# A change to a kernel

A Trainium2 kernel in raw Bass. Each change is traced through the code before it is run; then its result is given, and at the end why.

## The inputs

From the reference program:

~~~python
kernel_name = 'mk_seq_preln_d2_jaxref_r8_3d6d4e'
~~~

The reference program's inputs, by name, type and shape:

~~~text
L0_attn_x: float32 [1, 2048, 128]
L0_attn_w_qkv: float32 [384, 128]
L0_attn_w_proj: float32 [128, 128]
L0_attn_q_norm_w: float32 [8]
L0_attn_k_norm_w: float32 [8]
L0_ffn_w_freq_real: float32 [128, 128]
L0_ffn_w_freq_imag: float32 [128, 128]
L0_ffn_bias: float32 [128]
L1_attn_Wq: float32 [128, 128]
L1_attn_bq: float32 [128]
L1_attn_Wk: float32 [128, 128]
L1_attn_bk: float32 [128]
L1_attn_Wv: float32 [128, 128]
L1_attn_bv: float32 [128]
L1_attn_Wo: float32 [128, 128]
L1_attn_bo: float32 [128]
L1_attn_stdp: float32 [16]
L1_ffn_Wq: float32 [128, 2560]
L1_ffn_Wkv: float32 [128, 5120]
L1_ffn_Ws: float32 [128, 40]
L1_ffn_Wd: float32 [128, 40]
L1_ffn_Wo: float32 [64, 640]
~~~

## The kernel

This version passes the check below. Parts that the changes do not touch are left out, as marked.

~~~python
from contextlib import ExitStack
import numpy as np
import concourse.bass as bass
from concourse import mybir
F32 = mybir.dt.float32
F32R = mybir.dt.float32r
BF16 = mybir.dt.bfloat16
ALU = mybir.AluOpType
ACT = mybir.ActivationFunctionType
AX = mybir.AxisListType
P = 128
T = 2048
NT = T // P
D = 128
CH = 512
NC = T // CH
TPC = CH // P
H0, D0 = 16, 8
GH = 4
NG = H0 // GH
H1, E1, D1 = 8, 5, 64
TOP = 3
LN_EPS = 1e-5
RMS_EPS = 1e-6
NEG = -1e30
NP0, NP1 = 6, 5
NS = 2
NR = 2
LOW = -3e38
M1 = NT // 2
U1 = NC * M1
ACC = 6
RING0, RING1 = (4, 5, 7), (2, 3, 4, 5, 7)
# ... lines 34 to 36 left out
REST1 = (0.4, 0.55)
STAGE1 = (2.2, 3.0, 3.7)
MAX1 = 2.0
KEEP = {"pj": 28, "mix": 20, "lin": 14, "gates": 16, "end": 26}
def preparation0():
    out, late = [], None
    for g in range(NG):
        out += [(("stagek", g), 3), (("k", g, 0), 1), (("k", g, 1), 1)]
        if late:
            out.append((late, 1))
        out += [(("stageq", g), 3), (("q", g, 0), 1)]
        if g == 0:
            out += [(("rest", 0), 1), (("rest", 1), 1)]
        late = None
        for c in range(NC):
            if c + 1 < NC:
                out.append((("q", g, c + 1), 1))
            if c + 2 < NC:
                out.append((("k", g, c + 2), 1))
            items = []
            for i in range(TPC):
                for b in range(c + 1):
                    n = min(GH, TPC // (i + 1)) if b == c else 1
                    items += [(("max", g, c, i, b, h, n), 1) for h in range(0, GH, n)]
            if late:
                items.insert(5, (late, 1))
            out += items + [(("m", g, c), 0.5)]
            late = ("q2", g, c)
    return out + [(late, 1)]
# ... lines 66 to 80 left out
    at = lambda n: REST1[0] + REST1[1] * (n - TPC)
# ... lines 82 to 84 left out
        end = at(TPC * c + TPC - 1) + 0.2
        out += [(end + 1.2, hiq[c]), (end + 1.8, loq[c]), (end + 2.6, t[c][2])]
    return out
def preparation1():
    out = first_head()
    for h in range(H1):
        u = U1 * h
        first, last = PROJ1_SECOND if h == 1 else PROJ1
        start, step = u - U1 + first, (last - first) / NT
        if h:
            out += [(start - 1.6, ("w", h)), (start - 0.9, ("gate", h))]
            for n in range(NT):
                out += [(start + step * (n + j / 3), ("proj", h, n, j)) for j in range(3)]
            for c in range(NC):
                end = start + step * TPC * (c + 1)
                out += [(end + STAGE1[0], ("hik", h, c)), (end + STAGE1[0] + 0.01, ("hiq", h, c))]
                out += [(end + STAGE1[1], ("lok", h, c)), (end + STAGE1[1] + 0.01, ("loq", h, c))]
                out += [(end + STAGE1[2] + 0.3 * w, ("t", h, c, w)) for w in range(3)]
                if c % 2:
                    out.append((end + STAGE1[2] + 0.65, ("kd", h, c // 2)))
        for c in range(NC):
            if h == 0 and c == 0:
                continue
            end = u + M1 * c - MAX1
            start = end - M1 if c > 1 else u - MAX1 + 0.4 if c else u - U1 + last + STAGE1[2] + 0.9
            if h == 0 and c == 1:
                start, end = 5.0, end + 0.4
            if h == 0 and c == 2:
                start += 1.1
            pairs = [(h, TPC * c + i, p) for p in range(NC // 2) for i in range(TPC)]
            items = [("dif", *pairs[0])]
            for a, b in zip(pairs, pairs[1:] + [None]):
                items += [("dif", *b)] if b else []
                items.append(("max", *a))
            out += [(start + (end - start) * k / len(items), item) for k, item in enumerate(items)]
            out += [(end, ("m", h, c)), (end + 1.35, ("q2", h, c))]
    return sorted(out, key=lambda p: p[0])
def paced(preparation, units):
    places = {("q2", 0, c): MAX0[c] for c in range(NC)}
    places |= {("q2", g, NC - 1): units * g + MAX0[-1] for g in range(1, NG)}
    at, knots, costs = 0.0, [(0.0, -30.0)], []
    for step, cost in preparation:
        if step in places:
            knots.append((at, places[step]))
        costs.append(at)
        at += cost
    return [(float(np.interp(a, *zip(*knots))), step) for a, (step, _) in zip(costs, preparation)]
def merge(preparation, units, foreground):
    seq, i = [], 0
    for u in range(2 * units):
        while i < len(preparation) and preparation[i][0] < u / 2:
            seq.append(preparation[i][1])
            i += 1
        seq += foreground(u // 2, u % 2)
    assert i == len(preparation)
    return seq
class Ring:
    def __init__(self, banks, seq, by_dve, by_act):
        self.banks = banks
        self.turn, self.read, self.by_act, self.order = {}, {}, by_act, []
        counts = {True: 0, False: 0}
        for step in seq:
            if step[0] in by_dve + by_act:
                a = step[0] in by_act
                counts[a] += 1
                self.turn[step], self.read[step] = len(self.order), counts[a]
                self.order.append(step)
    def bank(self, step):
        return self.banks[self.turn[step] % len(self.banks)]
def build(nc, A):
    ctx = ExitStack()
    with ctx:
        def sem(name):
            return ctx.enter_context(nc.semaphore(name))
        def sbuf(stack, name, shape, dt=F32):
            return stack.enter_context(nc.sbuf_tensor(name, shape, dt))
        ps = ctx.enter_context(nc.psum_tensor("ps", [P, 8, CH], F32))
        x = sbuf(ctx, "x", [P, NT, D])
        ident = sbuf(ctx, "ident", [P, P])
# ... lines 164 to 174 left out
        sm = lambda name, shape, dt=F32: sbuf(small, name, shape, dt)
        wgate = sm("wgate", [P, 2, H1 * E1])
        wlin = sm("wlin", [P, 4, D])
        blin = sm("blin", [P, 3, D])
        bqcol = sm("bqcol", [P, 1])
        stdp = sm("stdp", [P, 3, H0])
        blockm = sm("blockm", [P, D])
        bd = sm("bd", [P, 2, D])
        bsum = sm("bsum", [P, H0])
        lden = sm("lden", [P, 2, TPC, H0])
        identr = sm("identr", [P, P], F32R)
        maskr = sm("maskr", [P, 2, P], F32R)
# ... lines 187 to 197 left out
        mix = s0("mix", [P, P])
# ... lines 199 to 217 left out
        xnT = s0("xnT", [P, T])
        linear = ExitStack()
        lt = sbuf(linear, "lt", [P, 2, 2, CH])
        aT = sbuf(linear, "aT", [P, T])
        a_n = sbuf(linear, "a_n", [P, NT, D])
# ... lines 223 to 225 left out
        qfT = sbuf(linear, "qfT", [P, T])
        kf = sbuf(linear, "kf", [P, NT, D])
        vf = sbuf(linear, "vf", [P, NT, D + 2])
# ... lines 229 to 275 left out
        s_load1 = sem("s_load1")
# ... lines 277 to 296 left out
        s_stagev = sem("s_stagev")
        s_turn0 = sem("s_turn0")
        s_read0d = sem("s_read0d")
        s_read0a = sem("s_read0a")
# ... lines 301 to 318 left out
        s_lin = sem("s_lin")
        s_lind = sem("s_lind")
        s_lina = sem("s_lina")
        s_lden = sem("s_lden")
        s_at = sem("s_at")
        s_aT = sem("s_aT")
        s_lq = sem("s_lq")
# ... lines 326 to 374 left out
        for c in range(NC):
# ... lines 376 to 380 left out
                if c == NC - 1 and kind in ("sd", "sd2"):
                    after0 += [(u + 2.0 + 1.6 * i, ("kv", b)) for b in ((0,) if kind == "sd" else (1, 2))]
            u += 1.8 + 1.6 * 9
            i = 3 * c
            for a, step in enumerate((("lin", i), ("lin", i + 1), ("ex", i), ("el", i), ("lin", i + 2), ("ex", i + 1),
                                      ("el", i + 1), ("ex", i + 2), ("el", i + 2))):
                after0.append((u + 0.8 * a, step))
            if c == NC - 1:
                after0.append((u + 3.3, ("keep", "lin")))
# ... lines 390 to 397 left out
        SEQ0 = merge(by_place(paced(preparation0(), 2 * N0) + after0), 2 * N0 * NG + 36, foreground0)
        NORM = {step: i for i, step in enumerate(
            [s for s in SEQ0 if s[0] in ("sd", "sd2")] + [("sd3", c) for c in range(NC)])}
        assert [s for s in SEQ0 if s[0] in ("pj", "mix")] == [
            ({"sd": "pj", "sd2": "mix"}[s[0]], s[1]) for s in NORM if s[0] != "sd3"]
        SEQ1 = merge(by_place(preparation1() + after1), U1 * H1 + 16, foreground1)
        ring0 = Ring(RING0, SEQ0, ("max", "F", "pj", "mix", "lin"), ("k", "q", "q2", "at", "lt", "lt2"))
        ring1 = Ring(RING1, SEQ1, ("proj", "max", "F", "y"), ("t", "dif", "q2", "zt"))
        PAIR1 = [step[1:] for step in SEQ1 if step[0] == "dif"]
        assert PAIR1 == [step[1:] for step in SEQ1 if step[0] == "max"]
        SLOT1 = {pair: i for i, pair in enumerate(PAIR1)}
        def wait_read(eng, ring, step):
            a, d = (s_read0a, s_read0d) if ring is ring0 else (s_read1a, s_read1d)
            eng.wait_ge(a if step[0] in ring.by_act else d, ring.read[step])
        def wait_turn(eng, ring, step):
            eng.wait_ge(s_turn0 if ring is ring0 else s_turn1, ring.turn[step] + 1)
        def diag(c, jt):
            return max(0, P * (jt - TPC * c))
        SUMS_DVE, SUMS_POOL = [], {}
        for step in SEQ1:
# ... lines 418 to 424 left out
        def wait_experts(eng, step):
            _, h, n, j = step
            if step in SUMS_DVE:
                eng.wait_ge(s_gaddv, SUMS_DVE.index(step) + 1)
            else:
                eng.wait_ge(s_gadd, SUMS_POOL[step if step in SUMS_POOL else ("proj", h, n, 2)])
        def wait_chunk_experts(eng, h, c, j):
            for n in (TPC * c + 2, TPC * c + 3):
                if n % 2 or ("proj", h, n, j) in SUMS_DVE:
                    wait_experts(eng, ("proj", h, n, j))
        def ranks(eng, order_after, hs, tiles):
            pairs = slice(2 * tiles.start, 2 * tiles.stop)
            rk = rank[:, pairs, hs, :]
            for r in range(1, E1):
                lo, hi = slice(0, E1 - r), slice(r, E1)
                b = beats[r][:, pairs, hs, :]
                order_after(eng.tensor_tensor(rk[:, :, :, lo], rk[:, :, :, lo], b, ALU.add))
                order_after(eng.tensor_tensor(rk[:, :, :, hi], rk[:, :, :, hi], b, ALU.subtract))
            return eng.tensor_scalar(topk[:].rearrange("p n a h e -> p (n a) h e")[:, pairs, hs, :], rk, TOP - 0.5, None,
                                     ALU.is_lt)
        first, rest = slice(0, GH), slice(GH, H0)
        def heads(i, hs):
            n = hs.stop - hs.start
            hh = slice(H0 * i + hs.start, H0 * i + hs.stop)
            a = qkv[:, :, 0:2 * D].rearrange("p n (h d) -> p n h d", d=D0)[:, :, hh, :]
            w = normw[:, i, :].unsqueeze(1).unsqueeze(1).to_broadcast([P, NT, n, D0])
            cos, sin = (rope[:, :, r, :].unsqueeze(2).to_broadcast([P, NT, n, D0 // 2]) for r in range(2))
            return a, ms[:, :, hh], tmp[:, :, hh, :], w, cos, sin
# ... lines 453 to 473 left out
        def by_expert(queue, eng, mc, i):
            h, c = mc // NC, mc % NC
            if i < TPC:
                n = TPC * c + i
                eng.tensor_tensor(onm[:, i] if h else z[:, n], on[:, i, :].unsqueeze(1).to_broadcast([P, E1, D1]),
                                  topk[:, n, 0, h, :].unsqueeze(2).to_broadcast([P, E1, D1]),
                                  ALU.mult).then_inc(s_onm, 1)
            if i and h:
                n = TPC * c + i - 1
                queue.wait_ge(s_onm, TPC * mc + i)
                eng.tensor_tensor(z[:, n], z[:, n], onm[:, i - 1], ALU.add).then_inc(s_z, 1)
# ... lines 485 to 527 left out
        def _(pe):
            def transpose_tiles(src, ready, count):
                for c in range(NC):
                    pe.wait_ge(ready, count(c))
                    for i in range(TPC):
                        n = TPC * c + i
                        mm = pe.transpose(ps[:, c, P * i:P * (i + 1)], src[:, n, :], ident[:])
                    mm.then_inc(s_tp, 1)
            pe.wait_ge(s_load, 16 * 12)
            transpose_tiles(xn, s_xn, lambda c: c + 1)
            for n in range(NT):
# ... lines 539 to 541 left out
                pe.matmul(ps[:, 4 + n % 4, 0:3 * D], xnT[:, P * n:P * (n + 1)], wqkv[:],
                          start=True, stop=True).then_inc(s_qkv, 1)
            pe.wait_ge(s_qkvev, NT)
            pe.wait_ge(s_const, 1)
            pe.matmul(ps[:, 0, 0:P], wfreq[:, 0, :], dft[:, 0, :], start=True, stop=False)
            pe.matmul(ps[:, 0, 0:P], wfreq[:, 1, :], dft[:, 1, :], start=False, stop=True)
            pe.matmul(ps[:, 1, 0:P], wfreq[:, 1, :], dft[:, 0, :], start=True, stop=False)
            pe.matmul(ps[:, 1, 0:P], wfreq[:, 0, :], ndft[:], start=False, stop=True).then_inc(s_mixw, 1)
            pe.wait_ge(s_mixc, 1)
            pe.matmul(ps[:, 2, 0:P], ab[:, 0, :], dft[:, 0, :], start=True, stop=False)
            pe.matmul(ps[:, 2, 0:P], ab[:, 1, :], ndft[:], start=False, stop=True).then_inc(s_mixw, 1)
            pe.wait_ge(s_mixc, 2)
            def take(ring, step):
                turn = ring.turn[step]
                if turn >= len(ring.banks):
                    wait_read(pe, ring, ring.order[turn - len(ring.banks)])
                return ring.bank(step)
            def chunk_transposes(ring, step, src, rows=P):
                b = take(ring, step)
                for i in range(TPC):
                    mm = pe.transpose(ps[0:rows, b, P * i:P * (i + 1)], src(i), ident[:])
                return mm
            def keep_clock(bank, kind):
                for _ in range(KEEP[kind]):
                    pe.transpose(ps[:, bank, 0:P], ident[:], ident[:])
            def key_values(c):
                pe.wait_ge(s_exp, 2 * N0 * NG)
                pe.wait_ge(s_lind, 3 * (c + 1))
                for n in range(TPC * c, TPC * (c + 1)):
                    mm = pe.matmul(ps[:, 0, 0:D + 2], kf[:, n, :], vf[:, n, :], start=n == 0, stop=n == NT - 1)
                return mm
            for step in SEQ0:
                kind = step[0]
                if kind == "k":
                    _, g, c = step
                    pe.wait_ge(s_stagek, g + 1)
                    chunk_transposes(ring0, step, lambda i: stagek[:, TPC * c + i, :, :].rearrange(
                        "p h r -> p (h r)")).then_inc(s_turn0, 1)
                elif kind in ("q", "q2"):
                    _, g, c = step
# ... lines 582 to 584 left out
                    chunk_transposes(ring0, step, lambda i: stageq[:, TPC * c + i, :, :].rearrange(
                        "p h r -> p (h r)")).then_inc(s_turn0, 1)
                elif kind == "max":
                    _, g, c, i, b, h, n = step
# ... lines 589 to 597 left out
                    if n > 1:
                        mm = pe.matmul(ps[:, bank, 0:w * n].rearrange("p (a k) -> p a k", a=n)[:, :, w - P:w], identr[:],
                                       maskr[:, 0, :].unsqueeze(1).to_broadcast([P, n, P]),
                                       start=False, stop=True, skip_group_check=True)
                    mm.then_inc(s_turn0, 1)
                elif kind == "S":
                    u = step[1]
# ... lines 605 to 618 left out
                elif kind == "V":
                    k = step[1]
                    g, (c, jt) = k // N0, STEPS0[k % N0]
                    off = diag(c, jt)
                    pe.wait_ge(s_stagev, g + 1)
                    pe.wait_ge(s_exp, 2 * k + 2)
                    if jt == 0 and g * NC + c:
# ... lines 626 to 632 left out
                elif kind == "F":
# ... lines 634 to 636 left out
                    chunk_transposes(ring0, step,
                                     lambda i: oT[:, m % 2, P * i:P * (i + 1)]).then_inc(s_turn0, 1)
                elif kind in ("at", "lt", "lt2"):
                    c = step[1]
                    if kind == "at":
                        wait_read(pe, ring0, ("F", NG - 1, c))
                    else:
                        pe.wait_ge(s_xn, NC + NORM["sd" if kind == "lt" else "sd2", c] + 1)
                    chunk_transposes(ring0, step, lambda i: xn[:, TPC * c + i, :]).then_inc(s_turn0, 1)
                elif kind == "lin":
                    i = step[1]
                    b = take(ring0, step)
                    wait_read(pe, ring0, ("lt2", i // 3))
                    pe.wait_ge(s_load1, 16 * 16)
                    if i % 3 == 0:
                        mm = pe.matmul(ps[:, b, :], wlin[:, 0, :], xnT[:, CH * (i // 3):CH * (i // 3 + 1)],
                                       start=True, stop=True)
                    else:
                        for a in range(2):
                            n = TPC * (i // 3) + 2 * (i % 3 - 1) + a
                            mm = pe.matmul(ps[:, b, 2 * D * a:2 * D * (a + 1)], xnT[:, P * n:P * (n + 1)],
                                           wlin[:, 1:3, :].rearrange("p a d -> p (a d)"), start=True, stop=True)
                    mm.then_inc(s_turn0, 1)
                elif kind == "kv":
                    key_values(step[1])
                elif kind == "keep":
                    keep_clock(1, step[1])
                elif kind in ("pj", "mix"):
                    c = step[1]
                    b = take(ring0, step)
                    wait_read(pe, ring0, ("at" if kind == "pj" else "lt", c))
                    for i in range(TPC):
                        n = TPC * c + i
                        mm = pe.matmul(ps[:, b, P * i:P * (i + 1)], xnT[:, P * n:P * (n + 1)],
                                       (wproj if kind == "pj" else mix)[:], start=True, stop=True)
                    mm.then_inc(s_turn0, 1)
            items = 3 * NC
            key_values(NC - 1).then_inc(s_lin, 1)
            pe.wait_ge(s_lind, items + 1)
            def numerators(c):
                if c >= 1:
                    pe.wait_ge(s_lden, c)
                for i in range(TPC):
                    n = TPC * c + i
                    pe.matmul(ps[:, c, P * i:P * (i + 1)], qfT[:, P * n:P * (n + 1)], bd[:, 0, :],
                              start=True, stop=True)
                    mm = pe.matmul(ps[:, 5, H0 * i:H0 * (i + 1)], qfT[:, P * n:P * (n + 1)], bsum[:],
                                   start=True, stop=True)
                mm.then_inc(s_lin, 1)
            def output(c):
                pe.wait_ge(s_lind, items + 2 + c)
                for i in range(TPC):
                    mm = pe.transpose(ps[:, c, P * i:P * (i + 1)], a_n[:, TPC * c + i, :], ident[:])
                mm.then_inc(s_at, 1)
                pe.wait_ge(s_aT, c + 1)
                if c >= 2:
                    pe.wait_ge(s_res, c - 1)
                for i in range(TPC):
                    n = TPC * c + i
                    mm = pe.matmul(ps[:, 6 + c % 2, P * i:P * (i + 1)], aT[:, P * n:P * (n + 1)], wlin[:, 3, :],
                                   start=True, stop=True)
                mm.then_inc(s_pj, 1)
            def transposes3(c):
                pe.wait_ge(s_xn, NC + NORM["sd3", c] + 1)
                for i in range(TPC):
                    mm = pe.transpose(ps[:, c, P * i:P * (i + 1)], xn[:, TPC * c + i, :], ident[:])
                mm.then_inc(s_tp, 1)
            def logits(c):
                pe.wait_ge(s_xnT, NC + c + 1)
                for i in range(TPC):
                    n = TPC * c + i
                    mm = pe.matmul(ps[:, 4 + c, 80 * i:80 * (i + 1)], xnT[:, P * n:P * (n + 1)],
                                   wgate[:, :, :].rearrange("p a f -> p (a f)"), start=True, stop=True)
                mm.then_inc(s_g1, 1)
# ... lines 711 to 715 left out
                if c >= 3:
                    transposes3(c - 3)
            logits(0)
            transposes3(2)
            logits(1)
            logits(2)
            transposes3(3)
            logits(3)
            pe.wait_ge(s_g2, NC)
            for step in SEQ1:
                kind = step[0]
                if kind == "proj":
# ... lines 728 to 733 left out
                    pe.matmul(o, xh[:, t], wl[:, j, :], start=False, stop=False)
                    pe.matmul(o, xl[:, t], wh[:, j, :], start=False, stop=True).then_inc(s_turn1, 1)
                elif kind == "t":
                    _, h, c, w = step
# ... lines 738 to 740 left out
                elif kind in ("dif", "max"):
# ... lines 742 to 750 left out
                    pe.matmul(ps[:, bank, :], q1T[h % 2][:, P * it:P * (it + 1)], keys,
                              start=True, stop=True).then_inc(s_turn1, 1)
                elif kind == "q2":
                    _, h, c = step
# ... lines 755 to 820 left out
        def _(act):
# ... lines 822 to 840 left out
            for step in SEQ0:
                kind = step[0]
                if kind in ("k", "q", "q2"):
# ... lines 844 to 848 left out
                    if kind == "k":
                        if g == 1:
                            act.wait_ge(s_pconst, 2)
                        for h in range(GH):
                            rows = slice(32 * h, 32 * h + 32)
                            ins = nc.scalar.activation(kM[g % 2][rows, h, CH * c:CH * (c + 1)], ps[rows, b, :],
                                                       ACT.Copy)
                        ins.then_inc(s_read0a, 1)
                    else:
                        nc.scalar.activation(qT[:, g % 2, CH * c:CH * (c + 1)], ps[:, b, :],
                                             ACT.Copy).then_inc(s_read0a, 1)
                elif kind == "S":
                    u = step[1]
# ... lines 862 to 868 left out
                elif kind == "O":
# ... lines 870 to 872 left out
                    if m >= 2:
                        wait_turn(act, ring0, ("F", (m - 2) // NC, (m - 2) % NC))
                    nc.scalar.activation(oT[:, m % 2, :], ps[:, ACC, :], ACT.Copy).then_inc(s_oT, 1)
                elif step == ("rest", 0):
                    act.wait_ge(s_ms, 2)
                    nc.scalar.activation(msg[:, :, :, GH:], msg[:, :, :, GH:], ACT.Sqrt, bias=eps[:, 1:2],
                                         scale=1.0 / D0).then_inc(s_rms, 1)
                elif kind in ("at", "lt", "lt2"):
                    c = step[1]
                    wait_turn(act, ring0, step)
                    nc.scalar.activation(xnT[:, CH * c:CH * (c + 1)], ps[:, ring0.bank(step), :],
                                         ACT.Copy).then_inc(s_read0a, 1)
                elif step == ("pj", NC - 1):
                    for i in range(2):
                        ins = nc.scalar.activation(k2T[i][D1:D1 + 1, :], ones[D1:D1 + 1, :].to_broadcast([1, T]), ACT.Copy)
                    ins.then_inc(s_row1, 1)
                elif kind == "ex":
                    i = step[1]
                    if i % 3 == 0:
                        wait_read(act, ring0, ("lin", i))
                    else:
                        act.wait_ge(s_lq, i - i // 3)
                    w = 2 * D if i % 3 else CH
                    nc.scalar.activation(lt[:, i % 2, 0, 0:w], lt[:, i % 2, 0, 0:w], ACT.Exp).then_inc(s_lina, 1)
            def cast_weights(h):
                act.wait_ge(s_w, 48 * (h + 1))
                for j in range(3):
                    if h:
                        wait_turn(act, ring1, ("proj", h - 1, NT - 1, j))
                    nc.scalar.activation(wh[:, j, :], wraw[:, j, :], ACT.Copy).then_inc(s_whi, 1)
            cast_weights(0)
            def tokens(c):
                act.wait_ge(s_tp, NC + c + 1)
                q = slice(CH * c, CH * (c + 1))
                nc.scalar.activation(xh[:, q], ps[:, c, :], ACT.Copy)
                nc.scalar.activation(xnT[:, q], ps[:, c, :], ACT.Copy).then_inc(s_xnT, 1)
            for c in range(NC + 1):
                if c < NC:
                    act.wait_ge(s_at, c + 1)
                    nc.scalar.activation(aT[:, CH * c:CH * (c + 1)], ps[:, c, :], ACT.Copy).then_inc(s_aT, 1)
                if c >= 3:
                    tokens(c - 3)
            def gate_exponents(c):
                act.wait_ge(s_g1, c + 1)
                nc.scalar.activation(gate[:, TPC * c:TPC * (c + 1)].rearrange("p n a h e -> p (n a h e)"),
                                     ps[:, 4 + c, 0:80 * TPC], ACT.Exp, scale=-1.0).then_inc(s_g2, 1)
            gate_exponents(0)
            tokens(2)
# ... lines 921 to 924 left out
            for step in SEQ1:
# ... lines 926 to 928 left out
                elif kind == "hik":
# ... lines 930 to 933 left out
                    nc.scalar.activation(sk1[:].rearrange("p n (a d) -> p n a d", a=2).bitcast(F32R),
                                         h_qk[:, 1, TPC * c:TPC * (c + 1), :].unsqueeze(2).to_broadcast([P, TPC, 2, D1]),
                                         ACT.Copy).then_inc(s_hik, 1)
                elif kind == "hiq":
                    _, h, c = step
# ... lines 939 to 941 left out
                    nc.scalar.activation(sq1[:, :, 0:D1].bitcast(F32R), h_qk[:, 0, TPC * c:TPC * (c + 1), :],
                                         ACT.Copy).then_inc(s_hiq, 1)
                elif kind == "t":
                    _, h, c, w = step
# ... lines 946 to 990 left out
        def _(dve):
            v = nc.vector
            order = [0]
            def link(ins):
                order[0] += 1
                ins.then_inc(s_dve, 1)
                dve.wait_ge(s_dve, order[0])
            def statistics(first, count):
                for n in range(first, first + count):
                    ins = v.bn_stats(stats[:, n, :], x[:, n, :])
                link(ins)
                for n in range(first, first + count):
                    ins = v.bn_aggr(meanvar[:, n, :], stats[:, n, :])
                ins.then_inc(s_mv, 1)
            def norm(first, count):
                for n in range(first, first + count):
                    ins = v.tensor_scalar(xn[:, n, :], x[:, n, :], meanvar[:, n, 0:1], rstd[:, n:n + 1],
                                          ALU.subtract, ALU.mult)
                    if n % TPC == TPC - 1:
                        ins.then_inc(s_xn, 1)
# ... lines 1011 to 1024 left out
            def squares(hs):
                for i in range(2):
                    a, _, t, _, _, _ = heads(i, hs)
                    ins = v.tensor_tensor(t, a, a, ALU.mult)
                link(ins)
                for i in range(2):
                    _, m, t, _, _, _ = heads(i, hs)
                    ins = v.tensor_reduce(m, t, AX.X, ALU.add)
                ins.then_inc(s_ms, 1)
# ... lines 1034 to 1041 left out
            for step in SEQ0:
# ... lines 1043 to 1071 left out
                elif kind == "max":
# ... lines 1073 to 1079 left out
                    else:
                        v.tensor_reduce(mxp[:, i, h:h + n, b], sc.rearrange("p (h k) -> p h k", h=n),
                                        AX.X, ALU.max).then_inc(s_read0d, 1)
                    last = step
                elif kind == "m":
                    _, g, c = step
                    wait_read(dve, ring0, last)
                    if g or c:
                        dve.wait_ge(s_m, NC * g + c)
                    link(v.tensor_reduce(mx[:], mxp[:, :, :, 0:c + 1], AX.X, ALU.max))
                    v.tensor_scalar(stageq[:, TPC * c:TPC * (c + 1), :, 24:25].bitcast(F32R), mx[:].unsqueeze(3),
                                    -1.0, None, ALU.mult).then_inc(s_m, 1)
                elif kind == "F":
                    _, g, c = step
# ... lines 1094 to 1099 left out
                    v.tensor_tensor(dst, o[:, :, :, 0:D0], rden[:].unsqueeze(3).to_broadcast([P, TPC, GH, D0]),
                                    ALU.mult).then_inc(s_read0d, 1)
                elif kind in ("pj", "mix"):
                    c = step[1]
# ... lines 1104 to 1107 left out
                    v.tensor_tensor(xc, ps[:, ring0.bank(step), :].rearrange("p (n d) -> p n d", n=TPC), xc,
                                    ALU.add).then_inc(s_read0d, 1)
                    wait_read(dve, ring0, step)
                    statistics(TPC * c, TPC)
                elif kind in ("ln", "ln2"):
                    c = step[1]
                    wait_read(dve, ring0, ("at" if kind == "ln" else "lt", c))
                    dve.wait_ge(s_rstd, NORM["sd" + kind[2:], c] + 1)
                    norm(TPC * c, TPC)
                elif kind == "lin":
                    i = step[1]
                    wait_turn(dve, ring0, step)
                    if i == 0:
                        dve.wait_ge(s_stagev, NG)
                        dve.wait_ge(s_sc, 2 * N0 * (NG - 1))
                        dve.wait_ge(s_load1, 16 * 16)
                        v.memset(vf[:, :, D:D + 1], 1.0)
                        v.memset(vf[:, :, D + 1:D + 2], 0.0)
                    if i >= 2:
                        dve.wait_ge(s_lind, i - 1)
                    b = ring0.bank(step)
                    if i % 3 == 0:
                        v.tensor_scalar(lt[:, i % 2, 0, :], ps[:, b, :], bqcol[:, 0:1], 0.0, ALU.add, ALU.min)
                        v.tensor_scalar(lt[:, i % 2, 1, :], ps[:, b, :], bqcol[:, 0:1], 0.0, ALU.add,
                                        ALU.max).then_inc(s_read0d, 1)
                        continue
                    n = TPC * (i // 3) + 2 * (i % 3 - 1)
                    kv = ps[:, b, :].rearrange("p (n a d) -> p n a d", n=2, a=2)
                    z0, z1 = (lt[:, i % 2, a, 0:2 * D].rearrange("p (n d) -> p n d", n=2) for a in range(2))
                    bk, bv = (blin[:, a, :].unsqueeze(1).to_broadcast([P, 2, D]) for a in range(2))
                    v.tensor_tensor(z1, kv[:, :, 0, :], bk, ALU.add)
                    v.tensor_tensor(vf[:, n:n + 2, 0:D], kv[:, :, 1, :], bv, ALU.add).then_inc(s_read0d, 1)
                    wait_read(dve, ring0, step)
                    link(v.tensor_scalar(z0, z1, 0.0, None, ALU.min))
                    v.tensor_scalar(z1, z1, 0.0, None, ALU.max).then_inc(s_lq, 1)
                elif kind == "el":
                    i = step[1]
                    dve.wait_ge(s_lina, i + 2)
                    if i % 3 == 0:
                        wait_read(dve, ring0, ("lin", i))
                        c = i // 3
                        out, z0, z1 = qfT[:, CH * c:CH * (c + 1)], lt[:, i % 2, 0, :], lt[:, i % 2, 1, :]
                    else:
                        dve.wait_ge(s_lq, i - i // 3)
                        n = TPC * (i // 3) + 2 * (i % 3 - 1)
                        out = kf[:, n:n + 2, :]
                        z0, z1 = (lt[:, i % 2, a, 0:2 * D].rearrange("p (n d) -> p n d", n=2) for a in range(2))
                    v.tensor_tensor(out, z0, z1, ALU.add).then_inc(s_lind, 1)
            link(v.tensor_scalar(stdp[:, 1, :], stdp[:, 1, :], 1.0, None, ALU.add))
            link(v.reciprocal(stdp[:, 2, :], stdp[:, 1, :]))
            link(v.tensor_tensor(bd[:, 1, :].rearrange("p (h d) -> p h d", d=D0),
                                 blockm[:].rearrange("p (h d) -> p h d", d=D0),
                                 stdp[:, 2, :].unsqueeze(2).to_broadcast([P, H0, D0]), ALU.mult))
            items = 3 * NC
            dve.wait_ge(s_lin, 1)
            v.tensor_tensor(bd[:, 0, :], ps[:, 0, 0:D], bd[:, 1, :], ALU.mult)
            v.tensor_scalar(bsum[:], blockm[:].rearrange("p (h d) -> p h d", d=D0)[:, :, 0], ps[:, 0, D:D + 1], None,
                            ALU.mult).then_inc(s_lind, 1)
            dve.wait_ge(s_lind, items + 1)
            def quotients(c):
                dve.wait_ge(s_lin, 2 + c)
                ld = lden[:, c % 2]
                v.tensor_scalar(ld, ps[:, 5, 0:TPC * H0].rearrange("p (n h) -> p n h", n=TPC), 1e-6, None,
                                ALU.add).then_inc(s_lden, 1)
                dve.wait_ge(s_lden, c + 1)
                link(v.reciprocal(ld, ld))
                v.tensor_tensor(a_n[:, TPC * c:TPC * (c + 1), :].rearrange("p n (h d) -> p n h d", d=D0),
                                ps[:, c, :].rearrange("p (n h d) -> p n h d", n=TPC, h=H0),
                                ld.unsqueeze(3).to_broadcast([P, TPC, H0, D0]), ALU.mult).then_inc(s_lind, 1)
            def residual(c):
                dve.wait_ge(s_pj, c + 1)
                dve.wait_ge(s_bo, c + 1)
                xc = x[:, TPC * c:TPC * (c + 1), :]
                ins = v.tensor_tensor(xc, ps[:, 6 + c % 2, :].rearrange("p (n d) -> p n d", n=TPC), xc, ALU.add)
                ins.then_inc(s_res, 1)
                dve.wait_ge(s_res, c + 1)
                statistics(TPC * c, TPC)
# ... lines 1185 to 1193 left out
            norm(TPC * (NC - 1), TPC)
            def gates(h, tiles):
                cols = gate[:, tiles, :, h, :]
                link(v.reciprocal(cols, cols))
                link(v.tensor_tensor(cols, cols, topk[:, tiles, :, h, :], ALU.mult))
            def sum_experts(step):
                _, h, n, j = step
                wait_read(dve, ring1, step)
                v.tensor_reduce(h_qk[:, j, n, :], gt[:, n % 2, j].rearrange("p e d -> p d e"), AX.X,
                                ALU.add).then_inc(s_gaddv, 1)
            def beaten(hs, tiles):
                link(v.tensor_scalar(gate[:, tiles, :, hs, :], gate[:, tiles, :, hs, :], 1.0, None, ALU.add))
                pairs = slice(2 * tiles.start, 2 * tiles.stop)
                g = gate[:].rearrange("p n a h e -> p (n a) h e")[:, pairs, hs, :]
                for r in range(1, E1):
                    ins = v.tensor_tensor(beats[r][:, pairs, hs, :], g[:, :, :, r:E1], g[:, :, :, 0:E1 - r], ALU.is_lt)
                return ins
# ... lines 1211 to 1306 left out
            def link(ins):
                order[0] += 1
                ins.then_inc(s_pool, 1)
                pool.wait_ge(s_pool, order[0])
# ... lines 1311 to 1319 left out
            def deviation(step):
                tiles = slice(TPC * step[1], TPC * (step[1] + 1))
                pool.wait_ge(s_mv, 2 + NORM[step])
                link(g_.tensor_scalar(rstd[:, tiles], meanvar[:, tiles, 1], LN_EPS, None, ALU.add))
                g_.tensor_tensor(rstd[:, tiles], rstd[:, tiles], power[:], ALU.pow).then_inc(s_rstd, 1)
# ... lines 1325 to 1355 left out
            def split_weights(h):
                for j in range(3):
                    pool.wait_ge(s_whi, 3 * h + j + 1)
                    g_.tensor_tensor(wl[:, j, :], wraw[:, j, :], wh[:, j, :].bitcast(F32),
                                     ALU.subtract).then_inc(s_wh, 1)
# ... lines 1361 to 1420 left out
_INPUTS = {
# ... lines 1422 to 1426 left out
_TRANSPOSED = {"wqkvT": "L0_attn_w_qkv", "wprojT": "L0_attn_w_proj", "lWq": "L1_attn_Wq", "lWk": "L1_attn_Wk",
# ... lines 1428 to 1442 left out
def kernel(**inputs):
# ... lines 1444 to 1452 left out
    aps = {k: nc.dram_tensor(f"in_{k}", a.shape, mybir.dt.from_np(a.dtype), kind="ExternalInput").ap()
           for k, a in arrays.items()}
    aps["out"] = nc.dram_tensor("out_0", (T, D), F32, kind="ExternalOutput").ap()
# ... lines 1456 to 1459 left out
~~~

## The check

Each version is built for the chip and then run in the instruction-level simulator with its race detector on. The run must end, and the outputs must be finite and agree with the reference within bounds. A version can fail by a data race, a semaphore race, a deadlock, NaN or inf, wrong values, a read of memory that it has not written, or a refusal by the build. The simulator fills memory that was never written with NaN and refuses most reads of bytes that still belong to an earlier tile. The race detector takes semaphore waits and drains, with what follows from them, as order. Queue order serves between TensorE's matmuls and transposes, except in the row-tile case below; on another engine it does not order a compute instruction's write after an earlier compute instruction's read, whatever the distance. It also counts as data races, when nothing orders them, two engines on one PSUM bank and 32-partition quadrant, reads included; two matmuls from different row tiles of one tiling mode into one bank and quadrant; and two Pool instructions in which different Q7 cores both read or both write the same 16 partitions, the cores being counted from each operand's start partition. A wait on an engine's compute instruction covers its earlier compute instructions. Most reads of SBUF or PSUM bytes last written under another tensor's name are refused, padding included.

## Change 1, to the kernel above

~~~diff
--- before.py
+++ after.py
@@ -37,7 +37,7 @@
 REST1 = (0.4, 0.55)
 STAGE1 = (2.2, 3.0, 3.7)
 MAX1 = 2.0
-KEEP = {"pj": 28, "mix": 20, "lin": 14, "gates": 16, "end": 26}
+KEEP = {"pj": 28, "mix": 20, "lin": 14, "norm2": 8, "norm3": 6, "gates": 16, "end": 18}
 def preparation0():
     out, late = [], None
     for g in range(NG):
@@ -179,8 +179,7 @@
         bqcol = sm("bqcol", [P, 1])
         stdp = sm("stdp", [P, 3, H0])
         blockm = sm("blockm", [P, D])
-        bd = sm("bd", [P, 2, D])
-        bsum = sm("bsum", [P, H0])
+        bd = sm("bd", [P, 2, H0, D0 + 1])
         lden = sm("lden", [P, 2, TPC, H0])
         identr = sm("identr", [P, P], F32R)
         maskr = sm("maskr", [P, 2, P], F32R)
@@ -319,7 +318,6 @@
         s_lin = sem("s_lin")
         s_lind = sem("s_lind")
         s_lina = sem("s_lina")
-        s_lden = sem("s_lden")
         s_at = sem("s_at")
         s_aT = sem("s_aT")
         s_lq = sem("s_lq")
@@ -381,9 +379,10 @@
                 if c == NC - 1 and kind in ("sd", "sd2"):
                     after0 += [(u + 2.0 + 1.6 * i, ("kv", b)) for b in ((0,) if kind == "sd" else (1, 2))]
             u += 1.8 + 1.6 * 9
-            i = 3 * c
-            for a, step in enumerate((("lin", i), ("lin", i + 1), ("ex", i), ("el", i), ("lin", i + 2), ("ex", i + 1),
-                                      ("el", i + 1), ("ex", i + 2), ("el", i + 2))):
+            parts = ((("linq", c), ("lin", c, 1), ("el", c, 0), ("lin", c, 2), ("ex", c, 1), ("el", c, 1), ("ex", c, 2),
+                      ("el", c, 2)) if c < NC - 1 else
+                     (("lin", c, 1), ("lin", c, 2), ("el", c, 1), ("linq", c), ("el", c, 2), ("el", c, 0)))
+            for a, step in enumerate(parts):
                 after0.append((u + 0.8 * a, step))
             if c == NC - 1:
                 after0.append((u + 3.3, ("keep", "lin")))
@@ -401,7 +400,7 @@
         assert [s for s in SEQ0 if s[0] in ("pj", "mix")] == [
             ({"sd": "pj", "sd2": "mix"}[s[0]], s[1]) for s in NORM if s[0] != "sd3"]
         SEQ1 = merge(by_place(preparation1() + after1), U1 * H1 + 16, foreground1)
-        ring0 = Ring(RING0, SEQ0, ("max", "F", "pj", "mix", "lin"), ("k", "q", "q2", "at", "lt", "lt2"))
+        ring0 = Ring(RING0, SEQ0, ("max", "F", "pj", "mix", "lin"), ("k", "q", "q2", "at", "lt", "lt2", "linq"))
         ring1 = Ring(RING1, SEQ1, ("proj", "max", "F", "y"), ("t", "dif", "q2", "zt"))
         PAIR1 = [step[1:] for step in SEQ1 if step[0] == "dif"]
         assert PAIR1 == [step[1:] for step in SEQ1 if step[0] == "max"]
@@ -411,6 +410,8 @@
             eng.wait_ge(a if step[0] in ring.by_act else d, ring.read[step])
         def wait_turn(eng, ring, step):
             eng.wait_ge(s_turn0 if ring is ring0 else s_turn1, ring.turn[step] + 1)
+        def place(c, part):
+            return 3 * c + (part if c < NC - 1 else (part - 1) % 3)
         def diag(c, jt):
             return max(0, P * (jt - TPC * c))
         SUMS_DVE, SUMS_POOL = [], {}
@@ -566,8 +567,11 @@
                     pe.transpose(ps[:, bank, 0:P], ident[:], ident[:])
             def key_values(c):
                 pe.wait_ge(s_exp, 2 * N0 * NG)
-                pe.wait_ge(s_lind, 3 * (c + 1))
+                if c < NC - 1:
+                    pe.wait_ge(s_lind, 3 * (c + 1))
                 for n in range(TPC * c, TPC * (c + 1)):
+                    if c == NC - 1 and n % 2 == 0:
+                        pe.wait_ge(s_lind, place(c, 1 + n % TPC // 2) + 1)
                     mm = pe.matmul(ps[:, 0, 0:D + 2], kf[:, n, :], vf[:, n, :], start=n == 0, stop=n == NT - 1)
                 return mm
             for step in SEQ0:
@@ -643,19 +647,29 @@
                     else:
                         pe.wait_ge(s_xn, NC + NORM["sd" if kind == "lt" else "sd2", c] + 1)
                     chunk_transposes(ring0, step, lambda i: xn[:, TPC * c + i, :]).then_inc(s_turn0, 1)
+                elif kind == "linq":
+                    c = step[1]
+                    b = take(ring0, step)
+                    wait_read(pe, ring0, ("lt2", c))
+                    pe.wait_ge(s_load1, 16 * 16)
+                    pe.matmul(ps[:, b, :], wlin[:, 0, :], xnT[:, CH * c:CH * (c + 1)],
+                              start=True, stop=True).then_inc(s_turn0, 1)
                 elif kind == "lin":
-                    i = step[1]
+                    _, c, part = step
                     b = take(ring0, step)
-                    wait_read(pe, ring0, ("lt2", i // 3))
                     pe.wait_ge(s_load1, 16 * 16)
-                    if i % 3 == 0:
-                        mm = pe.matmul(ps[:, b, :], wlin[:, 0, :], xnT[:, CH * (i // 3):CH * (i // 3 + 1)],
-                                       start=True, stop=True)
-                    else:
+                    last = c == NC - 1
+                    out = [ps[:, b, 2 * D * a:2 * D * (a + 1)] for a in range(2)]
+                    if last:
                         for a in range(2):
-                            n = TPC * (i // 3) + 2 * (i % 3 - 1) + a
-                            mm = pe.matmul(ps[:, b, 2 * D * a:2 * D * (a + 1)], xnT[:, P * n:P * (n + 1)],
-                                           wlin[:, 1:3, :].rearrange("p a d -> p (a d)"), start=True, stop=True)
+                            pe.matmul(out[a], ident[:], blin[:, 0:2, :].rearrange("p a d -> p (a d)"),
+                                      start=a == 0, stop=False, skip_group_check=True)
+                    wait_read(pe, ring0, ("lt2", c))
+                    for a in range(2):
+                        n = TPC * c + 2 * (part - 1) + a
+                        mm = pe.matmul(out[a], xnT[:, P * n:P * (n + 1)],
+                                       wlin[:, 1:3, :].rearrange("p a d -> p (a d)"), start=not last, stop=True,
+                                       skip_group_check=last)
                     mm.then_inc(s_turn0, 1)
                 elif kind == "kv":
                     key_values(step[1])
@@ -674,19 +688,16 @@
             key_values(NC - 1).then_inc(s_lin, 1)
             pe.wait_ge(s_lind, items + 1)
             def numerators(c):
-                if c >= 1:
-                    pe.wait_ge(s_lden, c)
+                w = H0 * (D0 + 1)
                 for i in range(TPC):
                     n = TPC * c + i
-                    pe.matmul(ps[:, c, P * i:P * (i + 1)], qfT[:, P * n:P * (n + 1)], bd[:, 0, :],
-                              start=True, stop=True)
-                    mm = pe.matmul(ps[:, 5, H0 * i:H0 * (i + 1)], qfT[:, P * n:P * (n + 1)], bsum[:],
-                                   start=True, stop=True)
+                    mm = pe.matmul(ps[:, 2 * (c % 2) + i // 2, w * (i % 2):w * (i % 2 + 1)], qfT[:, P * n:P * (n + 1)],
+                                   bd[:, 0].rearrange("p h r -> p (h r)"), start=True, stop=True)
                 mm.then_inc(s_lin, 1)
             def output(c):
                 pe.wait_ge(s_lind, items + 2 + c)
                 for i in range(TPC):
-                    mm = pe.transpose(ps[:, c, P * i:P * (i + 1)], a_n[:, TPC * c + i, :], ident[:])
+                    mm = pe.transpose(ps[:, 4 + c % 2, P * i:P * (i + 1)], a_n[:, TPC * c + i, :], ident[:])
                 mm.then_inc(s_at, 1)
                 pe.wait_ge(s_aT, c + 1)
                 if c >= 2:
@@ -716,8 +727,10 @@
                 if c >= 3:
                     transposes3(c - 3)
             logits(0)
+            keep_clock(3, "norm2")
             transposes3(2)
             logits(1)
+            keep_clock(3, "norm3")
             logits(2)
             transposes3(3)
             logits(3)
@@ -886,14 +899,34 @@
                     for i in range(2):
                         ins = nc.scalar.activation(k2T[i][D1:D1 + 1, :], ones[D1:D1 + 1, :].to_broadcast([1, T]), ACT.Copy)
                     ins.then_inc(s_row1, 1)
+                elif kind == "linq":
+                    c = step[1]
+                    i = place(c, 0)
+                    wait_turn(act, ring0, step)
+                    if c == 0:
+                        act.wait_ge(s_stagev, NG)
+                        act.wait_ge(s_load1, 16 * 16)
+                    else:
+                        act.wait_ge(s_lind, i - 1)
+                    b = ring0.bank(step)
+                    nc.scalar.activation(lt[:, i % 2, 0, :], ps[:, b, :], ACT.Exp, bias=bqcol[:, 0:1]).then_inc(s_lina, 1)
+                    nc.scalar.activation(lt[:, i % 2, 1, :], ps[:, b, :], ACT.Relu,
+                                         bias=bqcol[:, 0:1]).then_inc(s_read0a, 1)
+                elif kind == "lin" and step[1] == NC - 1:
+                    _, c, part = step
+                    i = place(c, part)
+                    wait_turn(act, ring0, step)
+                    act.wait_ge(s_lind, i - 1)
+                    keys = ps[:, ring0.bank(step), :].rearrange("p (n a d) -> p n a d", n=2, a=2)[:, :, 0, :]
+                    z0, z1 = (lt[:, i % 2, a, 0:2 * D].rearrange("p (n d) -> p n d", n=2) for a in range(2))
+                    nc.scalar.activation(z0, keys, ACT.Exp)
+                    nc.scalar.activation(z1, keys, ACT.Relu).then_inc(s_lina, 1)
                 elif kind == "ex":
-                    i = step[1]
-                    if i % 3 == 0:
-                        wait_read(act, ring0, ("lin", i))
-                    else:
-                        act.wait_ge(s_lq, i - i // 3)
-                    w = 2 * D if i % 3 else CH
-                    nc.scalar.activation(lt[:, i % 2, 0, 0:w], lt[:, i % 2, 0, 0:w], ACT.Exp).then_inc(s_lina, 1)
+                    _, c, part = step
+                    i = place(c, part)
+                    act.wait_ge(s_lq, 2 * c + part)
+                    nc.scalar.activation(lt[:, i % 2, 0, 0:2 * D], lt[:, i % 2, 0, 0:2 * D],
+                                         ACT.Exp).then_inc(s_lina, 1)
             def cast_weights(h):
                 act.wait_ge(s_w, 48 * (h + 1))
                 for j in range(3):
@@ -909,7 +942,7 @@
             for c in range(NC + 1):
                 if c < NC:
                     act.wait_ge(s_at, c + 1)
-                    nc.scalar.activation(aT[:, CH * c:CH * (c + 1)], ps[:, c, :], ACT.Copy).then_inc(s_aT, 1)
+                    nc.scalar.activation(aT[:, CH * c:CH * (c + 1)], ps[:, 4 + c % 2, :], ACT.Copy).then_inc(s_aT, 1)
                 if c >= 3:
                     tokens(c - 3)
             def gate_exponents(c):
@@ -1115,24 +1148,23 @@
                     dve.wait_ge(s_rstd, NORM["sd" + kind[2:], c] + 1)
                     norm(TPC * c, TPC)
                 elif kind == "lin":
-                    i = step[1]
+                    _, c, part = step
+                    i = place(c, part)
                     wait_turn(dve, ring0, step)
-                    if i == 0:
+                    if i == 1:
                         dve.wait_ge(s_stagev, NG)
                         dve.wait_ge(s_sc, 2 * N0 * (NG - 1))
                         dve.wait_ge(s_load1, 16 * 16)
                         v.memset(vf[:, :, D:D + 1], 1.0)
                         v.memset(vf[:, :, D + 1:D + 2], 0.0)
+                    n = TPC * c + 2 * (part - 1)
+                    kv = ps[:, ring0.bank(step), :].rearrange("p (n a d) -> p n a d", n=2, a=2)
+                    if c == NC - 1:
+                        dve.wait_ge(s_lina, i + 2)
+                        v.tensor_copy(vf[:, n:n + 2, 0:D], kv[:, :, 1, :]).then_inc(s_read0d, 1)
+                        continue
                     if i >= 2:
                         dve.wait_ge(s_lind, i - 1)
-                    b = ring0.bank(step)
-                    if i % 3 == 0:
-                        v.tensor_scalar(lt[:, i % 2, 0, :], ps[:, b, :], bqcol[:, 0:1], 0.0, ALU.add, ALU.min)
-                        v.tensor_scalar(lt[:, i % 2, 1, :], ps[:, b, :], bqcol[:, 0:1], 0.0, ALU.add,
-                                        ALU.max).then_inc(s_read0d, 1)
-                        continue
-                    n = TPC * (i // 3) + 2 * (i % 3 - 1)
-                    kv = ps[:, b, :].rearrange("p (n a d) -> p n a d", n=2, a=2)
                     z0, z1 = (lt[:, i % 2, a, 0:2 * D].rearrange("p (n d) -> p n d", n=2) for a in range(2))
                     bk, bv = (blin[:, a, :].unsqueeze(1).to_broadcast([P, 2, D]) for a in range(2))
                     v.tensor_tensor(z1, kv[:, :, 0, :], bk, ALU.add)
@@ -1141,39 +1173,42 @@
                     link(v.tensor_scalar(z0, z1, 0.0, None, ALU.min))
                     v.tensor_scalar(z1, z1, 0.0, None, ALU.max).then_inc(s_lq, 1)
                 elif kind == "el":
-                    i = step[1]
+                    _, c, part = step
+                    i = place(c, part)
                     dve.wait_ge(s_lina, i + 2)
-                    if i % 3 == 0:
-                        wait_read(dve, ring0, ("lin", i))
-                        c = i // 3
-                        out, z0, z1 = qfT[:, CH * c:CH * (c + 1)], lt[:, i % 2, 0, :], lt[:, i % 2, 1, :]
-                    else:
-                        dve.wait_ge(s_lq, i - i // 3)
-                        n = TPC * (i // 3) + 2 * (i % 3 - 1)
+                    if part:
+                        n = TPC * c + 2 * (part - 1)
                         out = kf[:, n:n + 2, :]
                         z0, z1 = (lt[:, i % 2, a, 0:2 * D].rearrange("p (n d) -> p n d", n=2) for a in range(2))
-                    v.tensor_tensor(out, z0, z1, ALU.add).then_inc(s_lind, 1)
-            link(v.tensor_scalar(stdp[:, 1, :], stdp[:, 1, :], 1.0, None, ALU.add))
-            link(v.reciprocal(stdp[:, 2, :], stdp[:, 1, :]))
-            link(v.tensor_tensor(bd[:, 1, :].rearrange("p (h d) -> p h d", d=D0),
-                                 blockm[:].rearrange("p (h d) -> p h d", d=D0),
-                                 stdp[:, 2, :].unsqueeze(2).to_broadcast([P, H0, D0]), ALU.mult))
+                    else:
+                        wait_read(dve, ring0, ("linq", c))
+                        out, z0, z1 = qfT[:, CH * c:CH * (c + 1)], lt[:, i % 2, 0, :], lt[:, i % 2, 1, :]
+                    if part and c < NC - 1:
+                        dve.wait_ge(s_lq, 2 * c + part)
+                        v.tensor_tensor(out, z0, z1, ALU.add).then_inc(s_lind, 1)
+                    else:
+                        v.scalar_tensor_tensor(out, z0, 1.0, z1, ALU.min, ALU.add).then_inc(s_lind, 1)
+                    if i == 2:
+                        link(v.tensor_scalar(stdp[:, 1, :], stdp[:, 1, :], 1.0, None, ALU.add))
+                        link(v.reciprocal(stdp[:, 2, :], stdp[:, 1, :]))
+                        link(v.tensor_tensor(bd[:, 1, :, 0:D0], blockm[:].rearrange("p (h d) -> p h d", d=D0),
+                                             stdp[:, 2, :].unsqueeze(2).to_broadcast([P, H0, D0]), ALU.mult))
             items = 3 * NC
             dve.wait_ge(s_lin, 1)
-            v.tensor_tensor(bd[:, 0, :], ps[:, 0, 0:D], bd[:, 1, :], ALU.mult)
-            v.tensor_scalar(bsum[:], blockm[:].rearrange("p (h d) -> p h d", d=D0)[:, :, 0], ps[:, 0, D:D + 1], None,
-                            ALU.mult).then_inc(s_lind, 1)
+            v.tensor_tensor(bd[:, 0, :, 0:D0], ps[:, 0, 0:D].rearrange("p (h d) -> p h d", d=D0), bd[:, 1, :, 0:D0],
+                            ALU.mult)
+            v.tensor_scalar(bd[:, 0, :, D0], blockm[:].rearrange("p (h d) -> p h d", d=D0)[:, :, 0],
+                            ps[:, 0, D:D + 1], None, ALU.mult).then_inc(s_lind, 1)
             dve.wait_ge(s_lind, items + 1)
             def quotients(c):
                 dve.wait_ge(s_lin, 2 + c)
-                ld = lden[:, c % 2]
-                v.tensor_scalar(ld, ps[:, 5, 0:TPC * H0].rearrange("p (n h) -> p n h", n=TPC), 1e-6, None,
-                                ALU.add).then_inc(s_lden, 1)
-                dve.wait_ge(s_lden, c + 1)
+                ld = lden[:, c % 2].rearrange("p (b n) h -> p b (n h)", b=2)
+                o = ps[:, 2 * (c % 2):2 * (c % 2) + 2, 0:2 * H0 * (D0 + 1)].rearrange("p b (m r) -> p b m r", r=D0 + 1)
+                link(v.tensor_scalar(ld, o[:, :, :, D0], 1e-6, None, ALU.add))
                 link(v.reciprocal(ld, ld))
-                v.tensor_tensor(a_n[:, TPC * c:TPC * (c + 1), :].rearrange("p n (h d) -> p n h d", d=D0),
-                                ps[:, c, :].rearrange("p (n h d) -> p n h d", n=TPC, h=H0),
-                                ld.unsqueeze(3).to_broadcast([P, TPC, H0, D0]), ALU.mult).then_inc(s_lind, 1)
+                v.tensor_tensor(a_n[:, TPC * c:TPC * (c + 1), :].rearrange("p (b n) (h d) -> p b (n h) d", b=2, d=D0),
+                                o[:, :, :, 0:D0], ld.unsqueeze(3).to_broadcast([P, 2, 2 * H0, D0]),
+                                ALU.mult).then_inc(s_lind, 1)
             def residual(c):
                 dve.wait_ge(s_pj, c + 1)
                 dve.wait_ge(s_bo, c + 1)
~~~

### Trace

**Step 1, hunks in order.**
- KEEP: adds "norm2": 8 and "norm3": 6; "end" becomes 18.
- `bd` becomes [P,2,16,9]; `bsum` and `s_lden` go. Net growth is 64 bytes per partition.
- Schedule: chunks 0-2 run linq, lin1, el0, lin2, ex1, el1, ex2, el2. Chunk 3 runs lin1, lin2, el1, linq, el2, el0.
- `Ring`: "linq" counted on `s_read0a`; `place` added.
- `key_values`: split waits for chunk 3.
- PE: `linq`; bias matmuls in chunk 3's `lin`.
- `numerators`: banks 2*(c%2)+i//2. `output`: bank 4+c%2. Two `keep_clock(3, ...)` calls.
- ACT: `linq`, chunk 3's `lin`, `ex`, and the aT bank.
- DVE: `lin`, `el`, the `stdp`/`bd` setup moved into `el`, and `quotients`.

**Step 2, numbering.** `place(c, part)` gives 0,1,2 / 3,4,5 / 6,7,8 for parts 0,1,2. For c=3, part 1 is 9, part 2 is 10 and part 0 is (0-1)%3 = 2, so 11.
- ACT raises `s_lina` in order linq, ex1, ex2 for c<3, then lin1, lin2, linq. That is place order.
- DVE raises `s_lind` as el0, el1, el2, then el1, el2, el0. That is place order too.
- `wait_ge(s_lina, i + 2)` implies one earlier increment in unseen lines, exactly as the old `el` did.
- `s_lq`: chunk 0 gives 1,2; chunk 1 gives 3,4; chunk 2 gives 5,6. `2 * c + part` matches each.

**Step 3, do the new waits cycle?** Chunk 3:
- ACT's lin1 waits `s_lind` >= 8 (places 0..7), and lin2 waits 9 (through place 8).
- DVE's lin1 waits `s_lina` 11, raised by ACT's lin1. DVE's lin2 waits 12.
- DVE el1 (place 9) waits 11. ACT's linq waits `s_lind` >= 10, raised by that el1, which precedes it in the sequence. el2 waits 12, and el0 waits 13 and the read of linq.

PE's final `key_values` waits 10 for n=12 (`place(3,1)+1`) and 11 for n=14. Every wait points backwards in the sequence, so there is no cycle here. Chunks 0-2 end one slot earlier than before, so the kv waits of 3, 6 and 9 stay behind their producers.

**Step 4, can an `lt` half be overwritten early?** Slot i%2.
- linq at i=3 writes slot 1 after `s_lind` >= 2, so el place 1 has finished reading.
- DVE's lin at i=2 waits 1, which is el0. i=9 waits 8 (place 7 read slot 1). i=10 waits 9. i=11 waits 10 (place 9 read slot 1).

First use: ACT's linq 0 drops the old `s_sc` wait. Does that expose an earlier tenant of the bytes? `wait_turn` orders ACT after PE's linq matmul and so after PE's earlier instructions. PE itself waited for `("lt2", 0)`, which follows ACT's copy and DVE's `norm`. Pool is covered by `s_stagev` and loads by `s_load1`. The `vf` memset and the first `qfT` write still follow DVE's own waits at i == 1, since lin1 precedes el0. Covered.

el0 reads both halves: Exp raises `s_lina`, Relu raises `s_read0a`, and `wait_read(dve, ring0, ("linq", c))` takes the second.

**Step 5, ACT and DVE on one bank in chunk 3.** ACT reads the keys and DVE copies the values from the same bank. The PSUM page of the Trainium skill says that even two readers on one bank and quadrant collide. DVE's `dve.wait_ge(s_lina, i + 2)` comes before `tensor_copy`, and the increment sits on Relu, the second ACT read. The reads cannot overlap. The bank's release is `s_read0d` on the copy, hence after both reads, so `take` is safe.

**Step 6, bias through PE.** `ident.T @ blin[:, 0:2]` puts bk|bv in every row, matching `wlin[:, 1:3]`.
- a=0 has start=True. By the PSUM page this clears the bits of the whole bank, then writes columns 0-255.
- a=1 has start=False, finds clear bits in 256-511 and overwrites.
- The two data matmuls use start=False and add on set bits.

No later start intervenes in that bank. Only the first of the four clears, so neither half is lost. `s_load1` is waited on before `blin` is read. The early bias writes go to the bank returned by `take`, not to lt2's bank.

**Step 7, values.** The old form is exp(min(z,0))+max(z,0); the new one is min(exp(z),1)+relu(z). For z=-2 both give e^-2, and for z=3 both give 4. In `el` parts of c<3, z0 is still exp(min), with a plain add. `bqcol` is per partition, right for q laid out as [d, token]. Chunk 3's keys carry their bias from PE.

**Step 8, `bd`.** The setup at i == 2 (el of chunk 0, part 2) follows `s_lina` >= 4, later than the old first `el`, and `s_load1`. Its three `link`s order the chain. Where `blockm` and `stdp` are first filled is left out. At the end, `bd[:, 0, :, 0:D0]` and `bd[:, 0, :, D0]` together write all 144 columns before the 13th `s_lind`, which PE waits for. `bd[:, 1, :, D0]` is unwritten; nothing printed reads it.

**Step 9, numerators and quotients.** w=144, so each bank holds 288 columns, within 512. Tile i lands in bank i//2 at half i%2. `o` is [P,2,32,9], `ld` is [P,2,32] and `a_n`'s view is [P,2,32,8]; (n h) merges because 128 = 16*8. Each DVE instruction has one PSUM tensor.

`lden` slot c%2 is rewritten by quotients(c). The link in quotients(c-1) waited for a later DVE instruction than c-2's read, so that reuse is ordered.

**Step 10, PSUM reuse.** numerators(2) overwrites banks 0-1 that quotients(0) reads. With `s_lden` gone, the order rests on `output(0)`'s `s_lind` wait of items+2 preceding it on PE. The driving loop's first lines are left out, so its exact interleave is not settled here. The tail `if c >= 3: transposes3(c - 3)` fits numerators running one ahead of output, which would give that order.
- Banks 4/5: `output(c)` waits `s_aT` c+1 itself, so output(2) follows the read of bank 4. The ring's last reads precede `s_lind` 13.
- With that interleave, transposes3(0) and (1) take banks 0-1 after quotients(2), via output(2). The `keep_clock(3, ...)` writes follow output(3)'s wait, so quotients(3) has left bank 3. transposes3(3) comes later on PE, and ACT reads only after its `s_tp`.
- logits(0) on bank 4 and logits(1) on bank 5 follow `s_aT` 3 and 4.

**Step 11, weighing.** No fault was found in the printed lines. The riskiest access is ACT and DVE sharing chunk 3's lin bank, closed by `dve.wait_ge(s_lina, i + 2)`. What remains open is the unseen numerators/output loop; a fault there would be a race on banks 0-3. The forecast is a pass.

Verdict before the run: it passes the check (chance of passing: 86 in 100).

### Result

The version passed the check. It also gave the right result on a Trainium2 chip.

## Why change 1 passed

A near version failed with a data race:

~~~text
PsumBankConflict: PSUM bank conflict (core 0): Activation READ(ps) and the earlier DVE READ(ps) both use PSUM bank 7, partitions 0-31, and nothing orders them: the earlier instruction is DVE instruction #1008 and engine Activation is only synchronized with DVE instructions through #1007.
Prior Instruction I-20979 : DVE TensorCopy wait:S[s_turn0]>=654 out=[dt.float32@vf_set+1560:[[2080, 128], [130, 2], [1, 128]]] in=[dt.float32@ps_set+3712:[[4096, 128], [256, 2], [1, 128]]]  update:S[s_read0d]++1
[cut]
~~~

From that version to this one:

~~~diff
--- before.py
+++ after.py
@@ -664,5 +664,5 @@
                         for a in range(2):
                             pe.matmul(out[a], ident[:], blin[:, 0:2, :].rearrange("p a d -> p (a d)"),
-                                      start=True, stop=False, skip_group_check=True)
+                                      start=a == 0, stop=False, skip_group_check=True)
                     wait_read(pe, ring0, ("lt2", c))
                     for a in range(2):
@@ -1161,4 +1161,5 @@
                     kv = ps[:, ring0.bank(step), :].rearrange("p (n a d) -> p n a d", n=2, a=2)
                     if c == NC - 1:
+                        dve.wait_ge(s_lina, i + 2)
                         v.tensor_copy(vf[:, n:n + 2, 0:D], kv[:, :, 1, :]).then_inc(s_read0d, 1)
                         continue
~~~

The easiest place to break was chunk 3's `lin` step, where ACT and DVE both read one ring bank: ACT's `Exp` and `Relu` take `keys`, and DVE's `v.tensor_copy(vf[:, n:n + 2, 0:D], kv[:, :, 1, :])` takes the values. `dve.wait_ge(s_lina, i + 2)` keeps it right. The increment sits on `Relu`, the second ACT read, so both reads have ended before the copy starts.

The near version lacks that wait. Its message names the copy: output offset 1560 is 12 * 130, so n = 12 (chunk 3, part 1, i = 9), and input offset 3712 is 7 * 512 + 128, so bank 7. The copy waited only for `s_turn0`. ACT is synchronized only through #1007 and the copy is #1008. The ACT read is likely `Exp` or `Relu` of the same step.

The rule that two engines may not touch one bank and quadrant unordered, reads included, is in the message and in the Trainium skill's PSUM page.

The other differing line, `start=a == 0`, prevents something else: a second `start=True` would clear the bits of the whole bank, so the first half's data would overwrite its bias (not run alone). On the chip this version gave the right result.

The trace in hindsight. The forecast was right. Step 5 decided it: it named ACT and DVE reading one bank and quoted the wait that the near version lacks. Step 6 closed the other differing line with the whole-bank clear. One sentence of step 7 is too wide: for c<3 the exp(min) form with a plain add holds in `el` parts 1 and 2 only, while part 0 takes `Exp` of the unclamped sum and the `ALU.min` form. Recounted: places 9, 10, 11 for chunk 3; `s_lina` 11 and 12 for the two copies; 144 columns per tile, 288 per bank; 64 bytes of growth.

Step 10 rested on the left-out numerators/output loop, and step 4's word on Pool rested on left-out uses of `s_stagev`. The pass settles both for the simulator's race detector, and the deadlock question of step 3. The correct chip result agrees but does not by itself prove an ordering.

To carry over. When a change gives two engines separate reads of one PSUM bank, check that one engine waits for the other's last read, even when the columns are disjoint. When a bias is put into a bank by several matmuls on the same partitions before the data matmuls add to it, check that only the first of them has `start=True`.
